# A change to a kernel

A Trainium2 kernel in raw Bass. Each change is traced through the code before it is run; then its result is given, and at the end why.

## The inputs

From the reference program:

~~~python
kernel_name = 'mk_adaln_d1_jaxref_r4_bb4f68'
~~~

The reference program's inputs, by name, type and shape:

~~~text
L0_attn_x: float32 [8, 2048, 256]
L0_attn_Wq: float32 [256, 1024]
L0_attn_Wk: float32 [256, 1024]
L0_attn_Wv: float32 [256, 1024]
L0_attn_Wo: float32 [1024, 256]
L0_attn_Wa: float32 [256, 16]
L0_attn_ba: float32 [16]
L0_ffn_gate_W: float32 [256, 8]
L0_ffn_gate_b: float32 [8]
L0_ffn_expert_W: float32 [8, 256, 256]
L0_ffn_expert_b: float32 [8, 256]
L0_c: float32 [8, 256]
L0_wmod: float32 [256, 1536]
~~~

## The kernel

This version passes the check below. Parts that the changes do not touch are left out, as marked.

~~~python
import concourse.bass as bass
from concourse import mybir
from contextlib import ExitStack
F32 = mybir.dt.float32
F32R = mybir.dt.float32r
ALU = mybir.AluOpType
ACT = mybir.ActivationFunctionType
AX_X = mybir.AxisListType.X
BATCH, SEQ, D = 8, 2048, 256
HEADS, DH = 16, 64
P_DIM = HEADS * DH
EXPERTS = 8
# ... lines 13 to 19 left out
CH = 128
CK = 64
SLICE = CH // 4
NCH = 4
GT = CH * NCH
NCK = GT // CK
NG = BATCH * SEQ // GT
GPB = SEQ // GT
KT = D // 128
PAIRS = HEADS // 2
PT = P_DIM // 128
VW = DH + 1
LO = 32
ROWS_B = 64
def after(eng, sem, count):
    if isinstance(count, int) and count <= 0:
        return
    eng.wait_ge(sem, count)
def exists(T):
    return not isinstance(T, int) or 0 <= T < NG
def leads(T):
    return isinstance(T, int) and T == -1
# ... lines 42 to 49 stand in the diff
    return (job, T + ahead, s if ahead == 0 else 1 - s, k) if exists(T + ahead) else (None, T, s, k)
def batch_row(T):
    b = T // GPB if isinstance(T, int) else T >> (GPB.bit_length() - 1)
    return b if isinstance(b, int) else b.with_bounds(min_val=0, max_val=BATCH - 1)
def attention_steps(eng, step):
    for T in (-1, 0, 1):
        for u in range(PAIRS):
# ... lines 57 to 61 left out
    for T in (NG - 2, NG - 1):
# ... lines 63 to 68 left out
    for T in range(GPB):
# ... lines 70 to 73 left out
    for T in range(NG - GPB, NG):
        group(T, T % GPB)
def adaln_block(nc, x, Wq, Wk, Wv, Wo, Wa, ba, gate_W, gate_b, expert_W, expert_b, c, wmod, out):
    tokens = x.rearrange("b (g c p) d -> (b g) p c d", p=CH, c=NCH)
    out_tokens = out.rearrange("b (g c p) d -> (b g) p c d", p=CH, c=NCH)
    x1_dram = nc.dram_tensor("x1_dram", [NG, CH, NCH, D], F32, kind="Internal").ap()
    rows_dram = nc.dram_tensor("rows_dram", [2, 2, PAIRS, 2, GT], F32, kind="Internal").ap()
    gates_dram = nc.dram_tensor("gates_dram", [2, BATCH, D], F32, kind="Internal").ap()
    with ExitStack() as keep:
        mod = keep.enter_context(nc.sbuf_tensor("mod", [128, 4, KT, BATCH], F32))
        ident = keep.enter_context(nc.sbuf_tensor("ident", [128, 128], F32))
# ... lines 85 to 91 stand in the diff
    with ExitStack() as ctx:
        def sb(name, shape, dt=F32):
            return ctx.enter_context(nc.sbuf_tensor(name, shape, dt))
        def sem(name):
            return ctx.enter_context(nc.semaphore(name))
# ... lines 97 to 103 left out
        ga = sb("ga", [128, BATCH, D])
        eye8 = sb("eye8", [128, NCK, CK])
        first = sb("chunk_first", [128, 1])
        later = sb("chunk_later", [128, 1])
        bound = sb("bound", [128, NG // 2])
        neg_bound = sb("neg_bound", [128, NG // 2])
        half_neg = sb("half_neg", [128, NCH])
        silu_t = sb("silu_t", [128, KT, BATCH])
# ... lines 112 to 117 stand in the diff
        rstd = sb("rstd", [128, NCH])
        h32 = sb("h32", [128, KT, GT])
        h_hi = [sb(f"h_hi{i}", [128, KT, GT + CK], F32R) for i in range(2)]
        h_lo = [sb(f"h_lo{i}", [128, KT, GT + CK], F32R) for i in range(2)]
        v_sb = sb("v_sb", [128, NCH, HEADS, VW])
# ... lines 123 to 125 left out
        a_row = sb("a_row", [HEADS, GT])
        lam_row = sb("lam_row", [HEADS, GT])
        a_bc = [sb(f"a_bc{i}", [128, GT]) for i in range(2)]
        lam_bc = [sb(f"lam_bc{i}", [128, GT]) for i in range(2)]
# ... lines 130 to 137 stand in the diff
        kd_sb = sb("kd_sb", [128, NCH, 128])
        s_mid = sb("s_mid", [128, 2, NCK - 1, VW])
        carry = sb("carry", [128, 2, PAIRS, VW])
        den = sb("den", [128, 2, NCH])
        rden = sb("rden", [128, 2, NCH])
        o_sb = sb("o_sb", [128, NCH, 128])
# ... lines 144 to 155 stand in the diff
        silu_e = sem("silu_e"); silu_step = sem("silu_step"); silu_ps = sem("silu_ps"); siluT_ready = sem("siluT_ready")
        mod_ps = sem("mod_ps"); mod_ready = sem("mod_ready"); gates_step = sem("gates_step")
        gates_stored = sem("gates_stored"); ga_loaded = sem("ga_loaded"); ba_ready = sem("ba_ready")
        x_loaded = sem("x_loaded"); res_loaded = sem("res_loaded"); x1_stored = sem("x1_stored")
        ln_step = sem("ln_step"); var_ready = sem("var_ready"); rstd_ready = sem("rstd_ready"); xn_ready = sem("xn_ready")
        hT_ps = sem("hT_ps"); h32_ready = sem("h32_ready"); h_hi_ready = sem("h_hi_ready"); h_lo_ready = sem("h_lo_ready")
        z_ps = sem("z_ps"); zb_ready = sem("zb_ready"); z_exp = sem("z_exp"); a_step = sem("a_step"); a_ready = sem("a_ready")
        arow_ps = sem("arow_ps"); a_row_ready = sem("a_row_ready"); lam_row_ready = sem("lam_row_ready")
        rows_stored = sem("rows_stored"); rows_seen = sem("rows_seen"); a_loaded = [sem(f"a_loaded{i}") for i in range(2)]; lam_loaded = [sem(f"lam_loaded{i}") for i in range(2)]
        v_ps = sem("v_ps"); v_ready = sem("v_ready")
        wo_ps = sem("wo_ps"); wo_scaled = sem("wo_scaled"); x1_ready = sem("x1_ready")
        stats_seen = sem("stats_seen"); norm_seen = sem("norm_seen"); inputs_seen = sem("inputs_seen")
        q_ps = sem("q_ps"); q_exp = sem("q_exp"); q_neg = sem("q_neg"); q_ready = sem("q_ready")
        k_ps = sem("k_ps"); k_exp = sem("k_exp"); k_neg = sem("k_neg"); k_ready = sem("k_ready")
# ... lines 170 to 183 stand in the diff
        def kept(t, raw):
            return [(wide(t[:, i * (t.shape[1] // len(raw)):(i + 1) * (t.shape[1] // len(raw)), :], "k n"), r) for i, r in enumerate(raw)]
        big_w = [(w_hi["wq"], w_lo["wq"], [v_flat[:, 0:W]]), (w_hi["wv"], w_lo["wv"], [v_flat[:, W:2 * W]]),
                 (w_hi["wk"], w_lo["wk"], [p_flat, qk_flat]),
                 (wo_hi[:, 0:PT // 2, :], wo_lo[:, 0:PT // 2, :], [res_flat]),
                 (wo_hi[:, PT // 2:, :], wo_lo[:, PT // 2:, :], [qs_flat])]
        LOADS = [1, 8, 2, 1, 1]
        SPLIT_AT = {0: (WQ,), 1: (WV,), 3: (WK,), 4: (WO0, WO1)}
# ... lines 192 to 195 left out
        def place(hd, ch):
            m = (ch - hd) % NCK
            return m % 2, m // 2
        def v_col(p, hd):
            return p // 4 * 8 + hd * 4 + p % 4
        block = ctx.enter_context(nc.Block())
        @block.sync
        def _(sp):
# ... lines 204 to 208 left out
            for half in range(2):
                for kt in range(KT):
                    sp.dma_start(wmod_part[half][kt], wm[:, kt, half * 3 * D:(half + 1) * 3 * D]).then_inc(wmod_loaded, 16)
            def load_weight(n, src):
                raws = big_w[n][2]
                rows = src.shape[0] // len(raws)
                for i, raw in enumerate(raws):
                    sp.dma_start(raw.rearrange("p (k n) -> p k n", n=src.shape[1]),
                                 src[i * rows:(i + 1) * rows].rearrange("(k p) n -> p k n", p=128)).then_inc(w_loaded[n], 16)
            load_weight(WQ, Wq)
            wv_heads = Wv.rearrange("(k p) (b q h d) -> k b h p q d", p=128, b=2, q=PAIRS // 2, h=2)
            for kt in range(KT):
                for half in range(2):
                    for hd in range(2):
                        at = kt * P_DIM + (half * 2 + hd) * (P_DIM // 4)
                        sp.dma_start(big_w[WV][2][0][:, at:at + P_DIM // 4].rearrange("p (q d) -> p q d", d=DH),
                                     wv_heads[kt, half, hd]).then_inc(w_loaded[WV], 16)
# ... lines 226 to 233 left out
            def store_rows(T, sT):
# ... lines 235 to 243 left out
                for hd in range(2):
                    sp.dma_start(rows_dram[sT, 1, :, hd, :], lam_row[hd * PAIRS:(hd + 1) * PAIRS, :]).then_inc(rows_stored, 16)
                sp.wait_ge(rows_stored, (T + 1) * 16 * ROW_STORES)
                sp.sem_inc(rows_seen)
            def step(T, s, u):
                Tb, pb, b = unit(T, u, 2)
                Tn, pn, n4 = unit(T, u, 4)
                sn = s if u + 4 < PAIRS else 1 - s
                if u == 1 and exists(T - 1):
                    after(sp, x1_ready, T * 2)
                    sp.dma_start(x1_dram[bass.ds(T - 1, 1)].rearrange("g p c d -> (g p) c d"), x_res[:, :, :])\
                      .then_inc(x1_stored, 16)
                if u == 1 and exists(T):
                    if isinstance(T, int) and T == 0:
                        sp.wait_ge(lo_split, WO0 + 1)
# ... lines 259 to 265 stand in the diff
                if u == 4 and exists(T + 1):
                    store_rows(T + 1, 1 - s)
                if exists(Tn):
                    slot = pn % 2
                    if exists(Tb):
                        sp.wait_ge(decay_ready, b + 1)
                    for half in range(2):
                        sp.dma_start(a_bc[slot][half * CK:(half + 1) * CK, :], rows_dram[sn, 0, pn, half].partition_broadcast(CK))\
                          .then_inc(a_loaded[slot], 16)
                    if exists(Tb):
                        sp.wait_ge(state_step, (b + 1) * NCK)
# ... lines 277 to 281 left out
            sp.wait_ge(x1_ready, 2 * NG)
            sp.dma_start(x1_dram[NG - 1], x_res[:, :, :]).then_inc(x1_stored, 16)
            sp.wait_ge(x1_stored, 16 * NG)
        @block.gpsimd
        def _(pool):
# ... lines 287 to 301 stand in the diff
            pool.memset(neg_bound[:, :], 0.0).then_inc(fills, 1)
            pool.memset(first[:, :], 0.0).then_inc(fills, 1)
            pool.memset(later[:, :], 1.0).then_inc(fills, 1)
            pool.memset(half_neg[:, :], -0.5).then_inc(consts_ready, 1)
            pool.wait_ge(fills, 6)
            pool.memset(bound[:, :].rearrange("p (r e) -> p r e", e=2)[:, :, 1:2], BIG).then_inc(consts_ready, 1)
            pool.memset(neg_bound[:, :].rearrange("p (r e) -> p r e", e=2)[:, :, 1:2], -BIG).then_inc(consts_ready, 1)
            pool.affine_select(out=ident[:, :], in_=ident[:, :], compare_op=ALU.not_equal, fill=1.0, base=0,
                               pattern=[[-1, 128]], channel_multiplier=1).then_inc(consts_ready, 1)
            for t, fill, pattern in ((eye8[:, :, :], 1.0, [[0, NCK], [-1, CK]]), (first[:, :], 1.0, [[-1, 1]]), (later[:, :], 0.0, [[-1, 1]])):
                pool.affine_select(out=t, in_=t, compare_op=ALU.not_equal, fill=fill, base=0, pattern=pattern,
                                   channel_multiplier=1).then_inc(fills, 1)
            pool.wait_ge(fills, 9)
# ... lines 315 to 322 stand in the diff
                pool.tensor_tensor(h_lo[s][:, kt, 0:GT], h32[:, kt, :], h_hi[s][:, kt, 0:GT].bitcast(F32), ALU.subtract)
                pool.tensor_tensor(h_lo[s][:, kt, GT:GT + CK], h32[:, kt, 0:CK], h_hi[s][:, kt, GT:GT + CK].bitcast(F32),
                                   ALU.subtract).then_inc(h_lo_ready, 1)
            def add_residual(T, j):
                if j == 0:
# ... lines 328 to 362 stand in the diff
            act.wait_ge(small_loaded, 16 * SMALL)
            act.activation(c_e, c_sb, ACT.Exp, scale=-1.0).then_inc(silu_e, 1)
            def split_weight(n):
                hi, _, raws = big_w[n]
                act.wait_ge(w_loaded[n], 16 * LOADS[n])
                for part, raw in kept(hi, raws):
                    ins = act.activation(part, raw, ACT.Copy)
                ins.then_inc(hi_split, 1)
            def v_out(T, half, t):
                act.wait_ge(v_ps, T * 8 + half * NCH + t + 1)
                hs = half * (HEADS // 2)
                act.activation(v_sb[:, t, hs:hs + HEADS // 2, 0:DH],
                               DENSE[:, :].rearrange("p (h d) -> p h d", d=DH), ACT.Copy).then_inc(v_ready, 1)
            def h_out(T, s):
                act.wait_ge(hT_ps, T * 2 + 2)
                act.wait_ge(mod_ready, 2)
                b = batch_row(T)
                for kt in range(KT):
                    act.activation(h32[:, kt, :], HT[kt][:, :], ACT.Identity, bias=mod[:, 0, kt, bass.ds(b, 1)],
                                   scale=mod[:, 1, kt, bass.ds(b, 1)]).then_inc(h32_ready, 1)
                for kt in range(KT):
                    act.wait_ge(h32_ready, T * 2 + kt + 1)
                    act.activation(h_hi[s][:, kt, 0:GT], h32[:, kt, :], ACT.Copy)
                    act.activation(h_hi[s][:, kt, GT:GT + CK], h32[:, kt, 0:CK], ACT.Copy).then_inc(h_hi_ready, 1)
            def dense_out(T, s, u, part):
# ... lines 388 to 392 left out
                if job == "a":
                    act.wait_ge(arow_ps, of + 1)
                    after(act, rows_stored, of * 16 * ROW_STORES)
                    act.activation(a_row[:, :], DENSE[0:HEADS, :], ACT.Copy).then_inc(a_row_ready, 1)
# ... lines 397 to 401 left out
            def step(T, s, u):
                n = T * PAIRS + u
                Ta, _, a = unit(T, u, 3)
# ... lines 405 to 409 left out
                if exists(T):
                    after(act, oT_lo_ready, n)
                    act.wait_ge(oT_ps, n + 1)
                    act.activation(oT32[:, :], K[:, :], ACT.Copy).then_inc(oT32_ready, 1)
                    act.activation(oT_hi[:, u, :], K[:, :], ACT.Copy).then_inc(oT_hi_ready, 1)
                dense_out(T, s, u, 1)
# ... lines 416 to 422 stand in the diff
                    if isinstance(Ta, int) and a == 0:
                        act.wait_ge(gates_stored, 16)
                    act.wait_ge(decay_ready, a + 1)
                    act.wait_ge(s_ps, a + 1)
                    for t in range(NCH):
                        for hd in range(2):
                            ins = act.activation(kd_sb[:, t, hd * DH:(hd + 1) * DH],
                                                 KTR[:, hd, t * CK:(t + 1) * CK], ACT.Copy,
                                                 scale=decay[:, hd, t, CK - 1:CK])
                    ins.then_inc(kd_ready, 1)
            attention_steps(act, step)
        @block.tensor
        def _(pe):
            pe.wait_ge(consts_ready, 7)
            pe.wait_ge(silu_step, 3)
            for kt in range(KT):
                mm = pe.transpose(DENSE[:, kt * BATCH:(kt + 1) * BATCH], c_e[:, kt * 128:(kt + 1) * 128],
                                  ident[0:BATCH, 0:BATCH])
            mm.then_inc(silu_ps, 1)
# ... lines 442 to 450 left out
            for g in range(2):
                for k2 in range(KT):
                    mm = pe.matmul(GATES[0:BATCH, g * D:(g + 1) * D], silu_t[:, k2, :],
                                   wmod_part[g][k2][:, 2 * D:3 * D], start=(k2 == 0), stop=(k2 == KT - 1))
            mm.then_inc(mod_ps, 1)
            pe.wait_ge(mod_ready, 3)
            pe.wait_ge(gates_step, 3)
            def three_pass(dst, pairs):
                last = len(pairs) - 1
                for n, (s_hi, s_lo, m_hi, m_lo) in enumerate(pairs):
                    pe.matmul(dst, s_hi, m_hi, start=(n == 0), stop=False)
                    pe.matmul(dst, s_hi, m_lo, start=False, stop=False)
                    mm = pe.matmul(dst, s_lo, m_hi, start=False, stop=(n == last))
                return mm
            def project(Tn, sn, p, w, dst, done):
                h, l = h_hi[sn], h_lo[sn]
                cols = slice(p * 128, (p + 1) * 128)
# ... lines 468 to 475 stand in the diff
                        mm = pe.transpose(HT[kt][:, ch * CH:(ch + 1) * CH], xn[:, ch, kt * 128:(kt + 1) * 128], ident[:, :])
# ... lines 477 to 482 stand in the diff
                            mm = pe.matmul(DENSE[at:at + SLICE, ch * HEADS:(ch + 1) * HEADS],
                                           h32[:, kt, ch * CH + at:ch * CH + at + SLICE],
                                           wa[:, kt, :].rearrange("p (q h) -> p h q", h=2),
                                           start=(kt == 0), stop=(kt == KT - 1))
                mm.then_inc(z_ps, 1)
            def arow_job(T):
                pe.wait_ge(a_ready, T + 1)
                pe.wait_ge(v_ready, T * 8 + 1)
                for ch in range(NCH):
                    mm = pe.transpose(DENSE[0:ROWS_B + HEADS, ch * CH:(ch + 1) * CH], a_cols[:, ch, :], ident[:, :])
                mm.then_inc(arow_ps, 1)
            def v_job(T, s, half, t):
                n = T * 8 + half * NCH + t
                if half == 0 and t == 0:
                    pe.wait_ge(zb_ready, T + 1)
# ... lines 498 to 503 stand in the diff
                else:
                    pe.wait_ge(v_ready, n)
                if isinstance(T, int) and T == 0 and n == 0:
                    pe.wait_ge(lo_split, WV + 1)
                pe.wait_ge(h_lo_ready, T * 2 + 2)
                for hd in range(2):
                    tok = slice(t * CH + hd * CK, (t + 1) * CH + hd * CK)
                    cols = slice((half * 2 + hd) * (P_DIM // 4), (half * 2 + hd + 1) * (P_DIM // 4))
                    mm = three_pass(DENSE[:, hd * D:(hd + 1) * D],
                                    [(h_hi[s][:, kt, tok], h_lo[s][:, kt, tok], w_hi["wv"][:, kt, cols],
                                      w_lo["wv"][:, kt, cols]) for kt in range(KT)])
                mm.then_inc(v_ps, 1)
            def wo_job(T, j):
                if j == 0:
                    after(pe, v_ready, T * 8 + (13 if exists(T + 1) else 8))
                    pe.wait_ge(oT_lo_ready, T * PAIRS + PAIRS - 1)
                    if isinstance(T, int) and T == 0:
                        pe.wait_ge(lo_split, WO1 + 1)
                else:
                    pe.wait_ge(wo_scaled, T * 2 + 1)
                for pt in range(PT):
                    if j == 0 and pt == PT - 1:
                        pe.wait_ge(oT_lo_ready, T * PAIRS + PAIRS)
                    for i in range(2):
                        tok = slice((2 * j + i) * CH, (2 * j + i + 1) * CH)
# ... lines 529 to 531 left out
                        mm = pe.matmul(dst, oT_lo[:, pt, tok], wo_hi[:, pt, :], start=False, stop=(pt == PT - 1 and i == 1))
                mm.then_inc(wo_ps, 1)
# ... lines 534 to 545 left out
            def step(T, s, u):
                n = T * PAIRS + u
                Tc, pc, c = unit(T, u, 1)
                Tb, pb, b = unit(T, u, 2)
                Ta, pa, a = unit(T, u, 3)
# ... lines 551 to 557 stand in the diff
                        pe.wait_ge(lo_split, WK + 1)
                    after(pe, oT_hi_ready, a - 3)
# ... lines 560 to 568 stand in the diff
                        pe.wait_ge(k_ready, a + 1)
                    else:
                        after(pe, oT_hi_ready, n)
                    pe.wait_ge(o_ready, n + 1)
                    for t in range(NCH):
                        mm = pe.transpose(K[:, t * CH:(t + 1) * CH], o_sb[:, t, :], ident[:, :])
                    mm.then_inc(oT_ps, 1)
                dense_job(T, s, u, 1)
                if exists(Tc):
                    pe.wait_ge(qs_ready, c + 1)
                    pe.wait_ge(state_step, c * NCK + NCK - 1)
                    after(pe, o_ready, c)
                    pe.sem_inc(inputs_seen)
                    for ch in range(NCK):
                        state = carry[:, sc, pc, :] if ch == 0 else s_mid[:, pc % 2, ch - 1, :]
                        query = slice(ch * CK, (ch + 1) * CK)
                        for hd in range(2):
# ... lines 586 to 606 stand in the diff
                    pe.sem_inc(inputs_seen)
                    for ch in range(NCK):
                        for hd in range(2):
                            half, t = place(hd, ch)
# ... lines 611 to 640 stand in the diff
            dve.wait_ge(silu_e, 1)
            dve.tensor_scalar(c_e, c_e, 1.0, None, ALU.add).then_inc(silu_step, 1)
            dve.wait_ge(silu_step, 1)
            dve.reciprocal(c_e, c_e).then_inc(silu_step, 1)
            dve.wait_ge(silu_step, 2)
            dve.tensor_tensor(c_e, c_e, c_sb, ALU.mult).then_inc(silu_step, 1)
            dve.tensor_scalar(ba2[:, :].rearrange("p (h q) -> p q h", h=2), ba_raw[:, :].rearrange("p (q h) -> p q h", h=2),
                              DECAY_BIAS_SHIFT, None, ALU.add).then_inc(ba_ready, 1)
# ... lines 649 to 651 left out
            dve.wait_ge(consts_ready, 7)
            dve.memset(a_cols[:, :, :], 0.0)
            def split_weight(n):
                hi, lo, raws = big_w[n]
                dve.wait_ge(hi_split, n + 1)
                for (low, raw), (high, _) in zip(kept(lo, raws), kept(hi, raws)):
                    ins = dve.tensor_tensor(low, raw, high.bitcast(F32), ALU.subtract)
                ins.then_inc(lo_split, 1)
            def wo_out(T, s, j):
                b = batch_row(T)
# ... lines 662 to 670 stand in the diff
                    dve.wait_ge(x_loaded, T * 16 + 16)
                dve.bn_stats(stats[:, ch, :], x_in[:, ch, :]).then_inc(ln_step, 1)
            def ln_variance(T):
                after(dve, xn_ready, T)
                dve.wait_ge(ln_step, T * 8 + NCH)
                dve.sem_inc(stats_seen)
# ... lines 677 to 681 left out
            def z_out(T):
                dve.wait_ge(z_ps, T + 1)
                dve.wait_ge(ba_ready, 1)
                dve.tensor_tensor(a_tok[:, :, :], DENSE[:, 0:NCH * HEADS].rearrange("p (c h) -> p c h", h=HEADS),
                                  ba2[:, :].unsqueeze(1).to_broadcast([128, NCH, HEADS]), ALU.add).then_inc(zb_ready, 1)
            def sigmoid_step(T, k):
                if k == 0:
                    dve.wait_ge(z_exp, T + 1)
                    dve.tensor_scalar(a_tok[:, :, :], a_tok[:, :, :], 1.0, None, ALU.add).then_inc(a_step, 1)
# ... lines 691 to 699 left out
            def decay_products(T):
# ... lines 701 to 703 left out
                dve.tensor_tensor_scan(lam_row[:, :], a_row[:, :], DENSE[ROWS_B:ROWS_B + HEADS, :], 0.0,
                                       ALU.mult, ALU.add).then_inc(lam_row_ready, 1)
# ... lines 706 to 713 left out
            def chain(Tb, sb_, pb, b):
                entry, nb = carry[:, sb_, pb, :], pb % 2
                if sb_ == 0 and not (isinstance(Tb, int) and Tb == 0):
                    i = Tb >> 1
                    dve.tensor_scalar(entry, entry, bound[:, bass.ds(i, 1)], neg_bound[:, bass.ds(i, 1)],
                                      ALU.min, ALU.max).then_inc(entry_clamped, 1)
                    dve.wait_ge(entry_clamped, Tb * (PAIRS // 2) - PAIRS + pb + 1)
                if isinstance(Tb, int) and b == 0:
                    dve.wait_ge(carry_ready, 1)
                dve.wait_ge(lam_loaded[nb], (Tb * (PAIRS // 2) + pb // 2 + 1) * 32)
                dve.wait_ge(u_ps, b + 1)
                for ch in range(NCK):
                    src = entry if ch == 0 else s_mid[:, nb, ch - 1, :]
# ... lines 727 to 732 stand in the diff
                n = T * PAIRS + u
                Tc, pc, c = unit(T, u, 1)
                Tb, pb, b = unit(T, u, 2)
                Ta, pa, a = unit(T, u, 3)
                na = pa % 2
                sb_ = s if u + 2 < PAIRS else 1 - s
                if exists(Ta):
                    dve.wait_ge(k_exp, a + 1)
                    dve.scalar_tensor_tensor(k_sb, K[:, :], 1.0, k_sb, ALU.add, ALU.max).then_inc(k_ready, 1)
                    dve.wait_ge(q_exp, a + 1)
                    dve.scalar_tensor_tensor(q_sb, Q[:, :], 1.0, q_sb, ALU.add, ALU.max).then_inc(q_ready, 1)
                    after(dve, p_ready, a)
                    dve.wait_ge(a_loaded[na], (Ta * (PAIRS // 2) + pa // 2 + 1) * 32)
                    dve.tensor_tensor_scan(decay[:, :, :, :].rearrange("p h t i -> p (h t i)"), a_bc[na][:, :],
                                           eye8[:, :, :].rearrange("p c i -> p (c i)"), 0.0, ALU.mult, ALU.add).then_inc(decay_ready, 1)
# ... lines 748 to 754 left out
                if exists(Tc):
                    dve.wait_ge(num_ps, c + 1)
                    num = NUM[:, :, 0:NCH * VW].rearrange("p h (c v) -> p h c v", v=VW)
                    after(dve, oT_ps, c)
                    dve.tensor_scalar(den[:, :, :].unsqueeze(3), num[:, :, :, DH:VW], DEN_EPS, None, ALU.add)\
                       .then_inc(den_step, 1)
                    dve.wait_ge(den_step, 2 * c + 1)
                    dve.reciprocal(rden[:, :, :], den[:, :, :]).then_inc(den_step, 1)
# ... lines 763 to 781 stand in the diff
            ln_variance(0)
            dve.wait_ge(mod_ps, 1)
            mods = MODS[:, 0:MOD_A * KT * BATCH].rearrange("p (m k b) -> p m k b", k=KT, b=BATCH)
            for m in range(MOD_A):
                dve.tensor_scalar(mod[:, m, :, :], mods[:, m, :, :], float(m % 2), None, ALU.add)\
# ... lines 787 to 793 left out
            dve.scalar_tensor_tensor(gates, gates_sign, -1.0, gates, ALU.add, ALU.mult).then_inc(gates_step, 1)
            attention_steps(dve, step)
def expert_phase(nc, x1_dram, gates_dram, gate_W, gate_b, expert_W, expert_b, out_tokens, mod, ident, bank):
# ... lines 797 to 799 left out
    EB_ROWS = 2 * LO + EXPERTS
    BLOCK_ADDS = 2 * EB
    with ExitStack() as ctx:
        def sb(name, shape, dt=F32):
            return ctx.enter_context(nc.sbuf_tensor(name, shape, dt))
        def sem(name):
            return ctx.enter_context(nc.semaphore(name))
# ... lines 807 to 812 left out
        gb = sb("gb", [128, BATCH, D])
# ... lines 814 to 816 left out
        xn = sb("xn2", [128, NCH, D])
# ... lines 818 to 831 left out
        HT, GATE, BIAS = bank[3][:, 0, :], bank[3][:, 1, :], [bank[4][:, i, :] for i in range(2)]
        loaded = sem("e_loaded"); eb_loaded = sem("eb_loaded"); ew_loaded = [sem(f"ew_loaded{i}") for i in range(EXPERTS // EB)]; gb_loaded = sem("gb_loaded"); hi_split = sem("e_hi_split"); lo_split = sem("e_lo_split")
# ... lines 834 to 837 left out
        hT_ps = sem("h2T_ps"); h32_ready = sem("h2_32_ready"); h_hi_ready = sem("h2_hi_ready"); h_lo_ready = sem("h2_lo_ready")
# ... lines 839 to 881 left out
        def _(pool):
# ... lines 883 to 887 left out
            def result(T, s, pair):
# ... lines 889 to 894 left out
                rows = x1[s][:, 2 * pair:2 * pair + 2, :]
# ... lines 896 to 942 left out
        def _(pe):
            def y_block(T, s, j):
# ... lines 945 to 949 left out
                for i in range(2):
                    y = Y[2 * (j % 2) + i]
                    tok = slice((2 * pair + i) * CH, (2 * pair + i + 1) * CH)
                    after(pe, y_added, T * ADDS + (j - 1) * BLOCK_ADDS - 1 + i)
                    for kt in range(KT):
                        pe.matmul(y[:, :], h[:, kt, tok], ew_hi[:, kt, ex, :], start=(kt == 0), stop=False)
                        pe.matmul(y[:, :], h[:, kt, tok], ew_lo[:, kt, ex, :], start=False, stop=False)
                        mm = pe.matmul(y[:, :], l[:, kt, tok], ew_hi[:, kt, ex, :], start=False, stop=(kt == KT - 1))
                    mm.then_inc(y_ps, 1)
            def transpose_h(Tn, kt):
                pe.wait_ge(xn_ready, Tn + 1)
                after(pe, h32_ready, Tn * 2 + kt)
                for ch in range(NCH):
                    mm = pe.transpose(HT[:, ch * CH:(ch + 1) * CH], xn[:, ch, kt * 128:(kt + 1) * 128], ident[:, :])
                mm.then_inc(hT_ps, 1)
            def gate(Tn):
# ... lines 966 to 969 left out
                for ch in range(NCH):
                    for kt in range(KT):
                        for at in range(0, CH, SLICE):
                            mm = pe.matmul(GATE[at:at + SLICE, ch * EXPERTS:(ch + 1) * EXPERTS],
# ... lines 974 to 976 left out
            def transpose_comb(Tn):
                pe.wait_ge(comb_split, Tn * 2 + 2)
                for ch in range(NCH):
                    mm = pe.transpose(GATE[0:EB_ROWS, ch * CH:(ch + 1) * CH], comb_cols[:, ch, :].bitcast(F32), ident[:, :])
                mm.then_inc(combT_ps, 1)
            def biases(T):
# ... lines 983 to 986 left out
                for j in range(2):
                    for i in range(2):
                        ch = 2 * j + i
                        mm = pe.matmul(BIAS[j][:, i * D:(i + 1) * D], combT[:, ch * CH:(ch + 1) * CH], eb[:, :],
# ... lines 991 to 1010 left out
        def _(dve):
# ... lines 1012 to 1018 left out
            def add(T, s, m):
# ... lines 1020 to 1032 left out
            def ln_stats(Tn, xs, ch):
                if ch == 0:
                    dve.wait_ge(x1_loaded[xs], (Tn - xs) * (16 // GPB) + 16)
                dve.bn_stats(stats[:, ch, :], x1[xs][:, ch, :]).then_inc(ln_step, 1)
# ... lines 1037 to 1045 left out
            def ln_apply(Tn, xs):
                dve.wait_ge(rstd_ready, Tn + 1)
                after(dve, hT_ps, Tn * 2)
                for ch in range(NCH):
                    ins = dve.tensor_scalar(xn[:, ch, :], x1[xs][:, ch, :], mean_var[:, ch, 0:1], rstd[:, ch:ch + 1],
                                            ALU.subtract, ALU.mult)
                ins.then_inc(xn_ready, 1)
            def h_low(Tn, sn):
                for kt in range(KT):
                    dve.wait_ge(h_hi_ready, Tn * 2 + kt + 1)
                    dve.tensor_tensor(h_lo[sn][:, kt, :], h32[:, kt, :], h_hi[sn][:, kt, :].bitcast(F32), ALU.subtract)\
                       .then_inc(h_lo_ready, 1)
# ... lines 1058 to 1164 left out
~~~

## The check

Each version is built for the chip and then run in the instruction-level simulator with its race detector on. The run must end, and the outputs must be finite and agree with the reference within bounds. A version can fail by a data race, a semaphore race, a deadlock, NaN or inf, wrong values, a read of memory that it has not written, or a refusal by the build. The simulator fills memory that was never written with NaN and refuses most reads of bytes that still belong to an earlier tile.

## Change 1, to the kernel above

~~~diff
--- before.py
+++ after.py
@@ -42,8 +42,8 @@
 def unit(T, u, ahead):
     Tn, p = (T, u + ahead) if u + ahead < PAIRS else (T + 1, u + ahead - PAIRS)
     return Tn, p, Tn * PAIRS + p
-DENSE_JOBS = {(0, 0): ("wo", -1, 1), (0, 1): ("v", 0, 5), (1, 0): ("v", 0, 6), (1, 1): ("v", 0, 7), (2, 0): ("h", 1, 0),
-              (3, 0): ("z", 1, 0), (3, 1): ("v", 1, 0), (4, 0): ("a", 1, 0), (4, 1): ("v", 1, 1), (5, 0): ("v", 1, 2),
+DENSE_JOBS = {(0, 0): ("wo", -1, 1), (0, 1): ("v", 0, 5), (1, 0): ("v", 0, 6), (1, 1): ("h", 1, 0), (2, 0): ("v", 0, 7),
+              (2, 1): ("z", 1, 0), (3, 0): ("v", 1, 0), (3, 1): ("a", 1, 0), (4, 0): ("v", 1, 1), (5, 0): ("v", 1, 2),
               (6, 0): ("v", 1, 3), (7, 0): ("v", 1, 4), (7, 1): ("wo", 0, 0)}
 def dense_at(T, s, u, part):
     job, ahead, k = DENSE_JOBS.get((u, part), (None, 0, 0))
@@ -85,7 +85,7 @@
         def psum(name, shape):
             return keep.enter_context(nc.psum_tensor(name, shape, F32))
         single = [psum(f"bank{i}", [128, 512]) for i in range(2)]
-        bank = single + [psum(name, [128, 2, 512]) for name in ("bank_scores", "bank_states", "bank_nums")]
+        bank = single + [psum(name, [128, 2, 512]) for name in ("bank_scores", "bank_dense", "bank_nums")]
         attention_phase(nc, tokens, Wq, Wk, Wv, Wo, Wa, ba, c, wmod, x1_dram, gates_dram, rows_dram, mod, ident, bank)
         expert_phase(nc, x1_dram, gates_dram, gate_W, gate_b, expert_W, expert_b, out_tokens, mod, ident, bank)
 def attention_phase(nc, tokens, Wq, Wk, Wv, Wo, Wa, ba, c, wmod, x1_dram, gates_dram, rows_dram, mod, ident, bank):
@@ -112,6 +112,7 @@
         x_in = sb("x_in", [128, NCH, D])
         x_res = sb("x_res", [128, NCH, D])
         xn = sb("xn", [128, NCH, D])
+        xo = sb("xo", [128, 2, D])
         stats = sb("stats", [128, NCH, 6])
         mean_var = sb("mean_var", [128, NCH, 2])
         var_eps = sb("var_eps", [128, NCH])
@@ -130,8 +131,8 @@
         oT_hi = sb("oT_hi", [128, PT, GT], F32R)
         oT_lo = sb("oT_lo", [128, PT, GT], F32R)
         oT32 = sb("oT32", [128, GT])
-        qk_sb = sb("qk_sb", [128, 2, GT])
-        q_sb, k_sb = qk_sb[:, 0, :], qk_sb[:, 1, :]
+        qk_sb = sb("qk_sb", [128, CK + 2 * GT])
+        eye, q_sb, k_sb = qk_sb[:, 0:CK], qk_sb[:, CK:CK + GT], qk_sb[:, CK + GT:CK + 2 * GT]
         qs_sb = sb("qs_sb", [128, 2, GT])
         decay = sb("decay", [128, 2, NCH, CK])
         p_sb = sb("p_sb", [128, 2, 2, NCH, CK])
@@ -144,12 +145,15 @@
         c_sb, c_e = h32[0:BATCH, 0, 0:D], h32[0:BATCH, 0, D:2 * D]
         gates = kd_sb[0:BATCH, :, :].rearrange("b c n -> b (c n)").rearrange("b (s d) -> b s d", s=2)
         gates_sign = o_sb[0:BATCH, :, :].rearrange("b c n -> b (c n)").rearrange("b (s d) -> b s d", s=2)
-        Q, K, SCORES, UPAIR, NUM = bank
-        DENSE = SCORES[:, 1, :]
+        Q, K, SCORES, EXTRA, NUM = bank
+        U_REST, DENSE = EXTRA[:, 0, :], EXTRA[:, 1, :]
         KTR, S = SCORES[:, :, 0:GT // 2], SCORES[:, :, GT // 2:GT]
-        HT = [DENSE, UPAIR[:, 0, :]]
+        HT = [U_REST, DENSE]
         MODS, GATES = SCORES[:, 0, :], NUM[:, 0, :]
-        U = [UPAIR[:, ch % 2, ch // 2 * VW:(ch // 2 + 1) * VW] for ch in range(NCK)]
+        KTR_S = SCORES[:, :, :].rearrange("p h (x t i) -> p h x t i", x=2, t=NCH)
+        U_IN_NUM = 6
+        U = [NUM[:, ch % 2, (NCH + ch // 2) * VW:(NCH + ch // 2 + 1) * VW] if ch < U_IN_NUM
+             else U_REST[:, (ch - U_IN_NUM) * VW:(ch - U_IN_NUM + 1) * VW] for ch in range(NCK)]
         wmod_loaded = sem("wmod_loaded"); small_loaded = sem("small_loaded"); w_loaded = [sem(f"w_loaded{i}") for i in range(5)]
         hi_split = sem("hi_split"); lo_split = sem("lo_split")
         consts_ready = sem("consts_ready"); carry_ready = sem("carry_ready"); ones_ready = sem("ones_ready"); fills = sem("fills")
@@ -170,14 +174,14 @@
         decay_ready = sem("decay_ready"); qs_ready = sem("qs_ready")
         s_ps = sem("s_ps"); p_ready = sem("p_ready")
         kd_ready = sem("kd_ready")
-        u_ps = sem("u_ps"); entry_clamped = sem("entry_clamped"); state_step = sem("state_step")
+        u_ps = sem("u_ps"); u_last_ps = sem("u_last_ps"); eye_ready = sem("eye_ready"); entry_clamped = sem("entry_clamped"); state_step = sem("state_step")
         inter_ps = sem("inter_ps"); num_ps = sem("num_ps"); den_step = sem("den_step"); o_ready = sem("o_ready")
         oT_ps = sem("oT_ps"); oT32_ready = sem("oT32_ready"); oT_hi_ready = sem("oT_hi_ready"); oT_lo_ready = sem("oT_lo_ready")
         def wide(t, dims):
             return t.rearrange(f"p {dims} -> p ({dims})")
         v_flat = wide(v_sb[:, :, :, :], "c h v")
         p_flat = wide(p_sb[:, :, :, :, :], "a h t i")
-        qk_flat, qs_flat, res_flat = wide(qk_sb[:, :, :], "a n"), wide(qs_sb[:, :, :], "a n"), wide(x_res[:, :, :], "c d")
+        qk_flat, qs_flat, res_flat = qk_sb[:, CK:CK + 2 * GT], wide(qs_sb[:, :, :], "a n"), wide(x_res[:, :, :], "c d")
         wmod_part = [[p_flat[:, 0:3 * D], qk_flat[:, 0:3 * D]], [qs_flat[:, 0:3 * D], res_flat[:, 0:3 * D]]]
         W = KT * P_DIM
         WQ, WV, WK, WO0, WO1 = range(5)
@@ -259,7 +263,7 @@
                     after(sp, x1_stored, T * 16)
                     sp.dma_start(x_res[:, :, :], tokens[bass.ds(T, 1)].rearrange("g p c d -> (g p) c d"))\
                       .then_inc(res_loaded, 16)
-                if u == 2 and exists(T + 2):
+                if u == 1 and exists(T + 2):
                     sp.wait_ge(xn_ready, T + 2)
                     sp.dma_start(x_in[:, :, :], tokens[bass.ds(T + 2, 1)].rearrange("g p c d -> (g p) c d"))\
                       .then_inc(x_loaded, 16)
@@ -287,15 +291,16 @@
             def reciprocal_deviation(T):
                 pool.wait_ge(var_ready, T + 1)
                 pool.tensor_tensor(rstd[:, :], var_eps[:, :], half_neg[:, :], ALU.pow).then_inc(rstd_ready, 1)
-            def ln_apply(T):
-                pool.wait_ge(rstd_ready, T + 1)
-                after(pool, x1_ready, T * 2 - 2)
-                after(pool, hT_ps, T * 2)
-                pool.sem_inc(norm_seen)
-                for ch in range(NCH):
+            def ln_apply(T, chunks):
+                if chunks[0] == 0:
+                    pool.wait_ge(rstd_ready, T + 1)
+                    after(pool, hT_ps, T * 2)
+                    pool.sem_inc(norm_seen)
+                for ch in chunks:
                     ins = pool.tensor_scalar(xn[:, ch, :], x_in[:, ch, :], mean_var[:, ch, 0:1], rstd[:, ch:ch + 1],
                                              ALU.subtract, ALU.mult)
-                ins.then_inc(xn_ready, 1)
+                if chunks[-1] == NCH - 1:
+                    ins.then_inc(xn_ready, 1)
             pool.memset(ident[:, :], 0.0).then_inc(fills, 1)
             pool.memset(eye8[:, :, :], 0.0).then_inc(fills, 1)
             pool.memset(bound[:, :], 0.0).then_inc(fills, 1)
@@ -315,8 +320,10 @@
             for t, fill, pattern in ((eye8[:, :, :], 1.0, [[0, NCK], [-1, CK]]), (first[:, :], 1.0, [[-1, 1]]), (later[:, :], 0.0, [[-1, 1]])):
                 pool.affine_select(out=t, in_=t, compare_op=ALU.not_equal, fill=fill, base=-CK, pattern=pattern,
                                    channel_multiplier=1).then_inc(consts_ready, 1)
+            pool.wait_ge(consts_ready, 6)
+            pool.tensor_copy(eye, eye8[:, 0, :]).then_inc(eye_ready, 1)
             reciprocal_deviation(0)
-            ln_apply(0)
+            ln_apply(0, range(NCH))
             pool.memset(carry[:, :, :, :], 0.0).then_inc(carry_ready, 1)
             def h_low(T, s, kt):
                 pool.wait_ge(h_hi_ready, T * 2 + kt + 1)
@@ -328,35 +335,37 @@
                     pool.wait_ge(res_loaded, (T + 1) * 16)
                 pool.wait_ge(wo_scaled, T * 2 + j + 1)
                 rows = x_res[:, 2 * j:2 * j + 2, :]
-                pool.tensor_tensor(rows, rows, xn[:, 2 * j:2 * j + 2, :], ALU.add).then_inc(x1_ready, 1)
+                pool.tensor_tensor(rows, rows, xo[:, :, :], ALU.add).then_inc(x1_ready, 1)
             def step(T, s, u):
                 n = T * PAIRS + u
                 Ta, pa, a = unit(T, u, 3)
                 na = pa % 2
-                if u == 0 and exists(T + 1) and not leads(T):
-                    reciprocal_deviation(T + 1)
+                if u == 0 and exists(T - 1):
+                    add_residual(T - 1, 0)
+                if u == 1 and exists(T - 1):
+                    add_residual(T - 1, 1)
                 if exists(T):
                     pool.wait_ge(oT32_ready, n + 1)
                     pool.wait_ge(oT_hi_ready, n + 1)
                     pool.tensor_tensor(oT_lo[:, u, :], oT32[:, :], oT_hi[:, u, :].bitcast(F32), ALU.subtract).then_inc(oT_lo_ready, 1)
-                if u == 0 and exists(T - 1):
-                    add_residual(T - 1, 0)
-                    add_residual(T - 1, 1)
-                if u == 1 and exists(T + 1) and not leads(T):
-                    ln_apply(T + 1)
-                if leads(T) and u == 4:
-                    pool.wait_ge(lo_split, WV + 1)
-                    pool.memset(v_sb[:, :, :, DH:VW], 1.0).then_inc(ones_ready, 1)
-                if u == 2 and exists(T + 1):
-                    for kt in range(KT):
-                        h_low(T + 1, 1 - s, kt)
                 if exists(Ta):
                     if isinstance(Ta, int) and a == 0:
                         pool.wait_ge(lo_split, WO1 + 1)
                     pool.wait_ge(lam_loaded[na], (Ta * (PAIRS // 2) + pa // 2 + 1) * 32)
-                    after(pool, num_ps, a - 1)
+                    after(pool, inter_ps, a - 1)
                     pool.wait_ge(q_ready, a + 1)
                     pool.tensor_tensor(qs_sb[:, na, :], lam_bc[na][:, :], q_sb, ALU.mult).then_inc(qs_ready, 1)
+                if u == 7 and exists(T + 2):
+                    reciprocal_deviation(T + 2)
+                    ln_apply(T + 2, (0, 1))
+                if u == 0 and exists(T + 1) and not leads(T):
+                    ln_apply(T + 1, (2, 3))
+                if u == 1 and exists(T + 1):
+                    for kt in range(KT):
+                        h_low(T + 1, 1 - s, kt)
+                if leads(T) and u == 4:
+                    pool.wait_ge(lo_split, WV + 1)
+                    pool.memset(v_sb[:, :, :, DH:VW], 1.0).then_inc(ones_ready, 1)
             attention_steps(pool, step)
         @block.scalar
         def _(act):
@@ -416,7 +425,7 @@
                 if leads(T):
                     for k in SPLIT_AT.get(u, ()):
                         split_weight(k)
-                if u == 3 and exists(T + 1):
+                if u == 2 and exists(T + 1):
                     act.wait_ge(zb_ready, T + 2)
                     act.activation(a_tok[:, :, :], a_tok[:, :, :], ACT.Exp, scale=-1.0).then_inc(z_exp, 1)
                 if exists(Ta):
@@ -468,8 +477,8 @@
                 three_pass(dst[:, :], [(w_hi[w][:, kt, cols], w_lo[w][:, kt, cols], h[:, kt, 0:GT], l[:, kt, 0:GT])
                                        for kt in range(KT)]).then_inc(done, 1)
             def h_job(T):
-                after(pe, v_ready, T * 8)
-                after(pe, state_step, ((T - 1) * PAIRS + 4) * NCK)
+                after(pe, v_ready, T * 8 - 1)
+                after(pe, state_step, ((T - 1) * PAIRS + 3) * NCK)
                 pe.wait_ge(xn_ready, T + 1)
                 for kt in range(KT):
                     for ch in range(NCH):
@@ -477,6 +486,7 @@
                     mm.then_inc(hT_ps, 1)
             def z_job(T):
                 pe.wait_ge(h32_ready, T * 2 + 2)
+                after(pe, v_ready, T * 8)
                 for ch in range(NCH):
                     for kt in range(KT):
                         for at in range(0, CH, SLICE):
@@ -498,6 +508,10 @@
                 elif half == 0 and t == 1:
                     pe.wait_ge(a_row_ready, T + 1)
                     pe.wait_ge(lam_row_ready, T + 1)
+                elif half == 1 and t == 3:
+                    if exists(T + 1):
+                        pe.wait_ge(h32_ready, T * 2 + 4)
+                    pe.wait_ge(v_ready, n)
                 elif half == 1 and t == 1:
                     after(pe, wo_scaled, T * 2)
                     pe.wait_ge(v_ready, n)
@@ -551,7 +565,6 @@
                 sa = s if u + 3 < PAIRS else 1 - s
                 sc = s if u + 1 < PAIRS else 1 - s
                 rows = [slice(i * CK, (i + 1) * CK) for i in range(2)]
-                free = a if exists(Ta) or not isinstance(Ta, int) else max(0, min(a, NG * PAIRS))
                 if exists(Ta):
                     pe.wait_ge(h_lo_ready, Ta * 2 + 2)
                     if isinstance(Ta, int) and a == 0:
@@ -560,9 +573,6 @@
                     project(Ta, sa, pa, "wk", K, k_ps)
                     after(pe, q_ready, a)
                     project(Ta, sa, pa, "wq", Q, q_ps)
-                if dense_at(T, s, u, 0)[0]:
-                    after(pe, kd_ready, free)
-                    after(pe, p_ready, free)
                 dense_job(T, s, u, 0)
                 if exists(T):
                     if exists(Ta):
@@ -586,21 +596,6 @@
                             mm = pe.matmul(NUM[rows[ch % 2], hd, ch // 2 * VW:(ch // 2 + 1) * VW], qs_sb[rows[hd], pc % 2, query],
                                            state[rows[hd], :], start=(ch < 2), stop=False)
                     mm.then_inc(inter_ps, 1)
-                if exists(Tb):
-                    pe.wait_ge(kd_ready, b + 1)
-                    if isinstance(Tb, int) and b == 0:
-                        pe.wait_ge(ones_ready, 1)
-                    pe.wait_ge(v_ready, Tb * 8 + (NCH if pb < PAIRS // 2 else 2 * NCH))
-                    after(pe, state_step, b * NCK)
-                    if u == 2 and exists(T + 1):
-                        pe.wait_ge(h32_ready, (T + 2) * 2)
-                    pe.sem_inc(inputs_seen)
-                    for ch in range(NCK):
-                        for hd in range(2):
-                            half, t = place(hd, ch)
-                            mm = pe.matmul(U[ch][rows[hd], :], kd_sb[rows[half], t, rows[hd]], v_sb[rows[half], t, v_col(pb, hd), :],
-                                           start=True, stop=True)
-                    mm.then_inc(u_ps, 1)
                 if exists(Tc):
                     pe.wait_ge(inter_ps, c + 1)
                     pe.wait_ge(p_ready, c + 1)
@@ -611,30 +606,43 @@
                             mm = pe.matmul(NUM[rows[ch % 2], hd, ch // 2 * VW:(ch // 2 + 1) * VW], p_sb[rows[half], pc % 2, hd, t, :],
                                            v_sb[rows[half], t, v_col(pc, hd), :], start=False, stop=(ch >= NCK - 2))
                     mm.then_inc(num_ps, 1)
+                def entering(chunks, done):
+                    for ch in chunks:
+                        for hd in range(2):
+                            half, t = place(hd, ch)
+                            mm = pe.matmul(U[ch][rows[hd], :], kd_sb[rows[half], t, rows[hd]], v_sb[rows[half], t, v_col(pb, hd), :],
+                                           start=True, stop=True)
+                    mm.then_inc(done, 1)
+                if exists(Tb):
+                    pe.wait_ge(kd_ready, b + 1)
+                    if isinstance(Tb, int) and b == 0:
+                        pe.wait_ge(ones_ready, 1)
+                    pe.wait_ge(v_ready, Tb * 8 + (NCH if pb < PAIRS // 2 else 2 * NCH))
+                    after(pe, state_step, b * NCK)
+                    after(pe, o_ready, max(b - 1, 0) if isinstance(b, int) else b - 1)
+                    if u == 1 and exists(T + 1):
+                        pe.wait_ge(h32_ready, (T + 1) * 2 + 1)
+                    pe.sem_inc(inputs_seen)
+                    entering(range(NCK - 1), u_ps)
                 if exists(Ta):
                     pe.wait_ge(k_ready, a + 1)
                     pe.wait_ge(q_ready, a + 1)
-                    if u in (0, 1, 5, 6) or (u in (3, 4) and exists(T + 1)):
-                        last = {0: 6, 1: 8, 3: 9, 4: 10, 5: 11, 6: 12}[u]
-                        pe.wait_ge(v_ready, T * 8 + last)
-                    if u == 2 and exists(T + 1):
-                        pe.wait_ge(h32_ready, (T + 2) * 2)
-                    if u == 7 and exists(T):
-                        pe.wait_ge(wo_scaled, T * 2 + 1)
-                    elif u == 7:
-                        pe.wait_ge(v_ready, T * 8 + 13)
+                    after(pe, kd_ready, a)
+                    after(pe, p_ready, a)
+                    if isinstance(Ta, int) and a == 0:
+                        pe.wait_ge(eye_ready, 1)
                     pe.sem_inc(inputs_seen)
                     for ch in range(NCK):
+                        eye_q = qk_sb[:, 0:2 * (ch + 1) * CK].rearrange("p (x i) -> p x i", x=2)[:, :, 0:CK]
                         for hd in range(2):
                             half, t = place(hd, ch)
-                            pe.matmul(KTR[rows[half], hd, t * CK:(t + 1) * CK], k_sb[rows[hd], ch * CK:(ch + 1) * CK], ident[rows[hd], rows[hd]],
-                                      start=True, stop=True)
-                    for ch in range(NCK):
-                        tok = slice(ch * CK, (ch + 1) * CK)
-                        for hd in range(2):
-                            half, t = place(hd, ch)
-                            mm = pe.matmul(S[rows[half], hd, t * CK:(t + 1) * CK], k_sb[rows[hd], tok], q_sb[rows[hd], tok], start=True, stop=True)
+                            mm = pe.matmul(KTR_S[rows[half], hd, :, t, :], k_sb[rows[hd], ch * CK:(ch + 1) * CK], eye_q[rows[hd], :, :],
+                                           start=True, stop=True)
                     mm.then_inc(s_ps, 1)
+                if exists(Tb):
+                    pe.wait_ge(u_ps, b + 1)
+                    pe.sem_inc(inputs_seen)
+                    entering((NCK - 1,), u_last_ps)
             attention_steps(pe, step)
         @block.vector
         def _(dve):
@@ -662,9 +670,9 @@
                 if j == 0 and isinstance(T, int) and T == 0:
                     dve.wait_ge(ga_loaded, 16)
                 dve.wait_ge(wo_ps, T * 2 + j + 1)
-                after(dve, x1_ready, T * 2)
+                after(dve, x1_ready, T * 2 + j)
                 gb = ga[:, bass.ds(b, 1), :].to_broadcast([128, 2, D])
-                dve.tensor_tensor(xn[:, 2 * j:2 * j + 2, :], DENSE[:, :].rearrange("p (c d) -> p c d", d=D), gb,
+                dve.tensor_tensor(xo[:, :, :], DENSE[:, :].rearrange("p (c d) -> p c d", d=D), gb,
                                   ALU.mult).then_inc(wo_scaled, 1)
             def ln_stats(T, ch):
                 if ch == 0:
@@ -727,6 +735,8 @@
                     dst = s_mid[:, nb, ch, :] if ch < NCK - 1 else carry[:, 1 - sb_, pb, :]
                     if ch:
                         dve.wait_ge(state_step, b * NCK + ch)
+                    if ch == U_IN_NUM:
+                        dve.wait_ge(u_last_ps, b + 1)
                     dve.scalar_tensor_tensor(dst, src, lam_bc[nb][:, (ch + 1) * CK - 1:(ch + 1) * CK], U[ch],
                                              ALU.mult, ALU.add).then_inc(state_step, 1)
             def step(T, s, u):
@@ -763,19 +773,19 @@
                     dve.wait_ge(den_step, 2 * c + 2)
                     dve.tensor_tensor(o_sb[:, :, :].rearrange("p c (h d) -> p h c d", d=DH), num[:, :, :, 0:DH],
                                       rden[:, :, :].unsqueeze(3).to_broadcast([128, 2, NCH, DH]), ALU.mult).then_inc(o_ready, 1)
-                if u == 3 and exists(T + 1):
+                if u == 2 and exists(T + 1):
                     sigmoid_step(T + 1, 0)
                 if exists(Ta):
                     dve.wait_ge(decay_ready, a + 1)
                     dve.wait_ge(kd_ready, a + 1)
                     dve.tensor_tensor(p_sb[:, na, :, :, :].rearrange("p h t i -> p h (t i)"), S,
                                       decay[:, :, :, :].rearrange("p h t i -> p h (t i)"), ALU.mult).then_inc(p_ready, 1)
-                if u == 3 and exists(T + 1):
+                if u == 2 and exists(T + 1):
                     sigmoid_step(T + 1, 1)
                     sigmoid_step(T + 1, 2)
-                if u >= NCH and exists(T + 2):
-                    ln_stats(T + 2, u - NCH)
-                    if u == PAIRS - 1:
+                if 3 <= u < 3 + NCH and exists(T + 2):
+                    ln_stats(T + 2, u - 3)
+                    if u == 2 + NCH:
                         ln_variance(T + 2)
             for ch in range(NCH):
                 ln_stats(0, ch)
~~~

### Trace

1. Hunks in order.
 - DENSE_JOBS: "h" to (1,1), v7 to (2,0), "z" to (2,1), v0 to (3,0), "a" to (3,1).
 - Bank 3 renamed `bank_dense`; new `xo` of 2 KiB per partition; `qk_sb` becomes flat with a 64-column `eye` in front.
 - Views: DENSE is EXTRA bank 1, U_REST is EXTRA bank 0, HT = [U_REST, DENSE], U[0..5] in NUM from column 260, U[6..7] in U_REST, KTR_S over SCORES.
 - New semaphores `u_last_ps`, `eye_ready`; `qk_flat` starts at CK.
 - SP: `x_in` load moves to u == 1.
 - Pool: `ln_apply` split by chunks, `eye` copy, residual from `xo`, step reordered, qs waits on `inter_ps`.
 - ACT: exp of z at u == 2.
 - PE: waits of `h_job`, `z_job` and v7 changed; `free` waits removed; U moved after the NUM group and split into chunks 0..6 and chunk 7; KTR and S fused.
 - DVE: `xo`, a wait on `u_last_ps`, sigmoid at u == 2, stats at u 3..6.

2. Dense jobs. At u=1 of group T, `h_job(T+1)` waits `v_ready` (T+1)*8-1 = 8T+7, so v6 has left DENSE. Its `state_step` wait is (8T+3)*8, so every chain up to unit 8T+2 has finished with U_REST. v7 at u=2 waits `h32_ready` 2T+4, so ACT has read both HT banks. `z_job(T+1)` waits `v_ready` 8T+8, which is v7 out. For T=-1 the counts are negative and skipped, and v7 has no job. At T=NG-1 `exists(T+1)` skips the h32 wait. These close.

3. `eye`. `affine_select` on `eye8` is the fifth increment of `consts_ready` on Pool (half_neg, bound, neg_bound, ident, eye8). `pool.wait_ge(consts_ready, 6)` therefore lies past it if Pool's increments come in issue order; each core works on its own 16 partitions and the copy stays within a partition. `eye8[:, 0, :]` has ones at p = i and p = i + 64, so both `rows[hd]` halves hold an identity. PE waits `eye_ready` at a == 0. `qk_flat` starts at column 64, so weight loads miss `eye`.

4. Fused matmul. For ch=0 the view is columns 0:128, x=0 is `eye`, x=1 starts at 64 = q column 0. For ch=7 it is 0:1024 and x=1 starts at 512 = 64 + 448, q column 448. The output is [64, 2, 64] at columns t*64 and 256+t*64 of one bank, 128 columns. Operands are fp32 SBUF with fp32 PSUM output. Legal, and the values equal the old ones. `after(pe, kd_ready, a)` and `after(pe, p_ready, a)` protect SCORES from the readers of unit a-1.

5. U inside the NUM banks. Do `start=True` writes of U spoil the NUM sum? The Trainium skill's PSUM page says such a matmul clears bits over bank × quadrants, not data. The order is now inter(c), intra(c), then U(b), so no NUM group is open. The next inter starts again with `start=(ch < 2)` in both row halves. Closed.

6. Could PE write U(b) into NUM while DVE reads NUM(c)? With b = c+1 the wait `o_ready >= b-1` = c covers only units below c. The place of `chain` in the DVE step is in left-out lines 748 to 754 or nearby. If it stands before the `num_ps` block, DVE first waits `u_ps` b+1 and `u_last_ps`, and reads NUM(c) only after U(b) is written. The call is not printed, so this is left open, leaning to safe. The next inter waits `state_step` c*8+7, past the reads of U[0..6]. Chunk 7 lies in U_REST, and DVE waits `u_last_ps` at ch == 6, before touching that bank.

7. At u == 1, U(b) writes U[6] after `h32_ready` (T+1)*2+1, so HT[0] has been read. Closed by that line.

8. Who else touches what the moved chunk 7 reads? It reads `kd_sb[rows[half], t, rows[hd]]`. `kd_sb` has a single buffer, [128, NCH, 128]. For ch=7, `place(0, 7)` gives half 1, t 3 and `place(1, 7)` gives m=6, half 0, t 3. ACT rewrites all of `kd_sb` for unit a = b+1 in the same step, for t in 0..3 and both hd, guarded by:
 `act.wait_ge(decay_ready, a + 1)`
 `act.wait_ge(s_ps, a + 1)`
 Before the change every U(b) matmul preceded the matmul carrying `s_ps`, so that wait covered the reads. Now PE issues chunks 0..6 (`u_ps`), KTR/S of a with `then_inc(s_ps, 1)`, then `pe.wait_ge(u_ps, b + 1)` and `entering((NCK - 1,), u_last_ps)`. Once `s_ps` reaches a+1, both ACT's kd write and PE's chunk 7 may run.

9. Does another chain order them? `decay_ready` a+1 comes from the scan in DVE's Ta block, printed before the Tc block, and its inputs are k/q, `p_ready` a and `a_loaded`. `a_loaded` for that slot depends on SP's wait on earlier units, not on `u_last_ps` of b. Only DVE's chain at ch == 6 waits `u_last_ps`, and ACT's printed kd block waits on nothing after it; the block from `if exists(Ta)` to the writes is printed whole. ACT's earlier waits in the step (k/q exp, `oT_ps`, dense outputs) concern PE work issued before `s_ps`. Part of ACT's step, 405 to 409, is left out, but it precedes the oT copy and nothing printed suggests a wait on chunk 7 there.

10. First trip: T=-1, u=6 gives b=0, a=1. PE posts `s_ps`=2, then reads `kd_sb` t=3 for unit 0; ACT, with `decay_ready` 2 and `s_ps` 2, writes `kd_sb` for unit 1. Nothing orders that write after the read. The t=3 blocks are ACT's last two of eight copies, so the values may often survive, yet the pair is unordered on every trip. The same holds in the middle (T, u=3) and at the last Ta.

11. Pool and LN. The `x_in` load for T+2 at u=1 waits `xn_ready` T+2, met by chunks (2,3) at u=0. Stats run at u=3..6, variance at u=6, reciprocal and chunks (0,1) at u=7. `ln_apply` waits `hT_ps` 2(T+2), posted at u=1. `xo`: DVE waits `x1_ready` T*2+j, so half 0 is consumed before half 1 is written; Pool runs residual 0 first at u=0 and residual 1 at u=1. No cycle. qs slot na was read by inter of a-2, and `inter_ps >= a-1` covers it.

12. Deadlock over `u_last_ps`: PE reaches chunk 7 after waits on k, q, kd and p, which DVE and ACT post either before the chain in this step or in the step before. No cycle shows. SBUF growth is about 2.25 KiB and no total can be formed.

13. Weighing. The `kd_sb` write-after-read between ACT and PE is met first, at a=1, on every schedule as a missing order. The NUM read of step 6 is only possible. Wrong values would be a later effect of the same fault. The forecast is a data race on `kd_sb`.

Verdict before the run: it fails with a data race (chance of passing: 7 in 100).

### Result

The version failed with a data race.

~~~text
RaceCondition: Single-core race (core 0)
WRITE(kd_sb) without proper synchronization with prior op READ(kd_sb) which is PE instruction #185, but this WRITE is only synchronized with PE instructions through #184.
Prior Instruction I-2917 :  PE Matmult out=[dt.float32@bank_dense_set+65:[[1024, 64], [1, 65]]] in=[dt.float32@v_sb_set+269360:[[4160, 64], [1, 65]], dt.float32@kd_sb_set+33152:[[512, 64], [1, 64]]] start_tensor_calc=True stop_tensor_calc=True tile_size=(64, 64) tile_position=(64, 0) 
Current Instruction I-1331 : ACT Activation out=[dt.float32@kd_sb_set+384:[[512, 128], [1, 64]]] in=[dt.float32@bank_scores_set+192:[[1024, 128], [1, 64]], 0, dt.float32@decay_set+255:[[512, 128], [1, 1]], 0] func=ActivationFunctionType.Copy 
~~~

## Trying a fix

Steps 8 to 10 found it. PE #185 reads `kd_sb` at partition 64, t=3, and writes `U[7]` (`bank_dense` column 65); ACT writes t=3, hd=0, ordered only through #184. ACT needs `u_last_ps` of unit a-1, hence count a, before its first copy.

~~~diff
--- before.py
+++ after.py
@@ -434,4 +434,5 @@
                     act.wait_ge(decay_ready, a + 1)
                     act.wait_ge(s_ps, a + 1)
+                    after(act, u_last_ps, a)
                     for t in range(NCH):
                         for hd in range(2):
~~~

Count a means chunk 7 of units 0 to a-1 has finished, so every old read of `kd_sb` precedes the eight copies. At a=0 the wait is skipped. PE posts this count after `s_ps` without needing the new `kd_ready`, so no cycle appears. The main remaining risk is a hidden conflict in the shared NUM banks, if DVE runs `chain` after its NUM reads; the left-out lines likely put it before. Chance of passing: 85 in 100.

The patched version deadlocked.

~~~text
DeadlockException: Deadlock detected!
simulate(): machine quiescent with 5 timeline(s) still parked — deadlock:
  The program has branches, so an instruction said to be still to come may never run.
  Core 0: SP is stuck at I-630 (DMACopy, kernel.py:287): x1_ready (Sem152) is 63 and must be >= 64. Everything found on this core that adds to it has run; PL I-1257 (TensorTensor, kernel.py:338) is the last in program order.
  Core 0: PL is stuck at I-12046 (EventSemaphore, just before kernel.py:894): barrier_Pool_Activation_PE_DVE_SP_gather (Sem96) is 3 and must be >= 4. SP I-12043 (Drain, just before kernel.py:866) would add 1, but comes 2 instructions after I-630, where SP is stuck; 4 more instructions would add to it.
[cut]
~~~

### A second try, on top of the first

The first fault is gone as far as this run reached; a deadlock now shows that the race had hidden. SP's DMACopy is stuck on `x1_ready` at 63 where 64 is needed, matching the closing `sp.wait_ge(x1_ready, 2 * NG)` with NG = 32, and every adder has run. The message is cut. The change moved `add_residual(T - 1, 1)` from u == 0 to u == 1. For group NG-1 that needs a Pool step at T = NG, u = 1. Likely the left-out step lines end at T = NG, u = 0: the final store stands outside `step`, and one increment is missing. Groups 0 to 30 add 62 and residual 0 adds one. The repair must issue residual 1 at T = NG, u = 0, as before the change, and keep the later place elsewhere.

~~~diff
--- before.py
+++ after.py
@@ -343,5 +343,7 @@
                 if u == 0 and exists(T - 1):
                     add_residual(T - 1, 0)
-                if u == 1 and exists(T - 1):
+                    if not exists(T):
+                        add_residual(T - 1, 1)
+                if u == 1 and exists(T - 1) and exists(T):
                     add_residual(T - 1, 1)
                 if exists(T):
~~~

At T = NG, `exists(T)` is false, so both residuals run at u = 0 and `x1_ready` reaches 64. DVE's second `wo_out` needs count 63, which residual 0 posts first, and Pool then waits for `wo_scaled` 64, so no cycle appears. The guard at u = 1 would prevent a second add only if a step at T = NG, u = 1 were issued. A conflict in the expert phase, not reached before, remains possible but little there changed. Chance of passing: 88 in 100.

The patched version passed the check.

The patched version passed. The first try's run had shown no race with `after(act, u_last_ps, a)` as far as it reached. Both hunks cure their faults, though the guard was never run without that wait; nothing was run on a chip. The second try guessed at left-out lines where it ends the steps at T = NG, u = 0; the stuck count and the pass bear it out. Given up: ACT's `kd_sb` copies no longer overlap chunk 7, and the last residual keeps its old place at u = 0.

## Why change 1 failed

The first rule is the message's: a compute engine's write must be synchronized with another compute engine's prior read of the same bytes. In the passing kernel every U matmul stood before the matmul that posts `s_ps`, so ACT's wait on `s_ps` covered the reads of the single `kd_sb` too. The Trainium skill's architecture page says that engines run in parallel and synchronize only through semaphores, so a chip has the hazard as well, though six earlier copies may often hide it (not run).

The second rule: a wait for a total over all groups is met only if every increment is issued, including those of the last, shortened trip. Before the change both residuals stood at u = 0, which the tail reaches.

The trace in hindsight. Step 11 is false at the tail, where it says that Pool runs residual 1 at u=1: for T = NG that step is never issued, and the first try's run showed the deadlock that follows. Its "No cycle" misses the point, since the hang needs no cycle, only an increment that never comes. Steps 11 and 12 looked for a cycle without the unprinted tail of `attention_steps`.

Step 2 has a harmless slip: for T = -1 the `v_ready` count of `z_job(0)` is 0, not negative, and is skipped all the same.

Step 8 decided the verdict, by seeing that `s_ps` no longer covers the chunk 7 reads; step 10 gave the trip. Recounted: `place(0, 7)` is half 1, t 3; T = -1, u = 6 gives b = 0, a = 1 and `s_ps` 2; t = 3 holds the last two of eight copies; growth is 2048 + 256 bytes. The first result settles step 9's doubt: the unprinted ACT lines hold no ordering wait.

Step 6 rested on the unprinted place of `chain`; the patched version leaves those lines alone and passes, which settles them for the simulator only.

To carry over. When part of a matmul group is moved past the instruction whose semaphore frees the buffer of its operand, list every wait on that semaphore and check whether the moved reads are still covered. When work is moved to a later step, check that the last trip still reaches that step.
